# A change to a kernel

A Trainium2 kernel in raw Bass. Each change is traced through the code before it is run; then its result is given, and at the end why.

## The inputs

The reference program's inputs, by name, type and shape:

~~~text
L0_attn_a_x: float32 [8, 256, 128]
L0_attn_a_Wr: float32 [128, 128]
L0_attn_a_Wk: float32 [128, 128]
L0_attn_a_Wv: float32 [128, 128]
L0_attn_a_Wo: float32 [128, 128]
L0_attn_a_decay: float32 [128]
L0_attn_a_ln_w: float32 [128]
L0_attn_b_rotation_params: float32 [16, 8]
L0_attn_b_entangle_params: float32 [16, 8]
L0_ffn_gate_w: float32 [128, 8]
L0_ffn_gate_b: float32 [8]
L0_ffn_w1: float32 [8, 128, 256]
L0_ffn_b1: float32 [8, 256]
L0_ffn_w2: float32 [8, 256, 128]
L0_ffn_b2: float32 [8, 128]
L1_attn_a_time_decay: float32 [16, 1]
L1_attn_a_time_first: float32 [16, 1]
L1_attn_a_time_mix: float32 [1, 1, 128]
L1_attn_a_Wk: float32 [128, 128]
L1_attn_a_Wv: float32 [128, 128]
L1_attn_a_Wr: float32 [128, 128]
L1_attn_a_Wo: float32 [128, 128]
L1_attn_b_A_log: float32 [128, 16]
L1_attn_b_W_xdt: float32 [64, 128]
L1_attn_b_b_xdt: float32 [64]
L1_attn_b_W_dt: float32 [128, 64]
L1_attn_b_b_dt: float32 [128]
L1_attn_b_W_B: float32 [16, 128]
L1_attn_b_b_B: float32 [16]
L1_attn_b_W_C: float32 [16, 128]
L1_attn_b_b_C: float32 [16]
L1_attn_b_D: float32 [128]
L1_ffn_gamma: float32 [128]
L1_ffn_beta: float32 [128]
L1_ffn_w_q: float32 [2048, 128]
L1_ffn_keys: float32 [8, 32, 2, 128]
L1_ffn_key_in: float32 [1024, 128]
L1_ffn_key_out: float32 [1024, 128]
~~~

## The kernel

This version passes the check below. Parts that the changes do not touch are left out, as marked.

~~~python
import concourse.bass as bass
from concourse import mybir
from contextlib import ExitStack
F32 = mybir.dt.float32
F32R = mybir.dt.float32r
BF16 = mybir.dt.bfloat16
F16 = mybir.dt.float16
U32 = mybir.dt.uint32
ALU = mybir.AluOpType
ACT = mybir.ActivationFunctionType
AX = mybir.AxisListType
B, T, D = 8, 256, 128
N = B * T
NT = N // 128
CW = 512
NC = N // CW
BPC = CW // T
HEADS, HD = 16, 8
E, HID, TOPE = 8, 256, 2
HT = HID // 128
NS, DTR = 16, 64
PH, NK = 8, 32
TOPK = 8
NE = NK * NK
ET = NE // 128
LN_EPS, RMS_EPS, BN_EPS = 1e-5, 1e-6, 1e-5
W_STEP, W_ROWS = 32, 96
SPLITS = 7
(V_ROT, V_ENT, V_MIX, V_BDT, V_D, V_GAMMA, V_BETA, V_BXDT, V_BBC) = range(9)
def chunk(c, w=CW):
# ... lines 31 to 92 left out
def high_part(e, dst, src):
    return e.tensor_scalar(dst.bitcast(U32), src.bitcast(U32), CUT, CUT, ALU.logical_shift_right, ALU.logical_shift_left)
def product(e, out, w, x, start=True, stop=True):
    pairs = ((0, 0), (0, 1), (1, 0))
    for i, (a, b) in enumerate(pairs):
        mm = e.matmul(out, w[a], x[b], start=start and i == 0, stop=stop and i == len(pairs) - 1)
    return mm
class Kit:
    pass
def phase(nc, k):
    ctx = ExitStack()
    made = ctx.enter_context
    sems = []
    def clear():
        nc.clear_and_free_semaphores(sems)
        nc.all_engine_barrier()
    ctx.callback(clear)
    def sb(name, shape, dt=F32):
        return made(nc.sbuf_tensor(f"{name}_{k.stage}", shape, dt))
    def sem(name):
        sems.append(nc.alloc_semaphore(name=f"{name}_{k.stage}"))
        return sems[-1]
# ... lines 115 to 121 stand in the diff
    kr = t["L1_ffn_keys"].rearrange("(g h) n p c -> g (h n) p c", g=2)
    for g in range(2):
        e.dma_start(raw.keys[:, g, :, :], kr[g]).then_inc(raw.keys_loaded, 16)
    e.dma_start(raw.wq[:, :, :], t["L1_ffn_w_q"].rearrange("(s p) d -> p s d", p=128)).then_inc(raw.keys_loaded, 16)
    e.dma_start(k.key_out[:, :, :], t["L1_ffn_key_out"].rearrange("(s p) d -> p s d", p=128)).then_inc(raw.rest_loaded, 16)
    e.dma_start(k.gate_w[:, :], t["L0_ffn_gate_w"]).then_inc(raw.rest_loaded, 16)
    e.dma_start(k.gate_b[:, :], t["L0_ffn_gate_b"].rearrange("(n a) -> n a", a=1)).then_inc(raw.rest_loaded, 16)
    e.dma_start(k.A[:, :], t["L1_attn_b_A_log"]).then_inc(raw.rest_loaded, 16)
    def row(v, lo, n):
        return raw.small[v:v + 1, 0, lo:lo + n]
    for v, name in ((V_BDT, "L1_attn_b_b_dt"), (V_D, "L1_attn_b_D"), (V_GAMMA, "L1_ffn_gamma"), (V_BETA, "L1_ffn_beta")):
        e.dma_start(row(v, 0, D), t[name].rearrange("(a n) -> a n", a=1)).then_inc(raw.small_loaded, 16)
    for v, name in ((V_ROT, "L0_attn_b_rotation_params"), (V_ENT, "L0_attn_b_entangle_params")):
        e.dma_start(row(v, 0, D), t[name].rearrange("(o h) d -> o (h d)", o=1)).then_inc(raw.small_loaded, 16)
    e.dma_start(row(V_MIX, 0, D), t["L1_attn_a_time_mix"].rearrange("a b n -> (a b) n")).then_inc(raw.small_loaded, 16)
# ... lines 137 to 139 left out
    e.dma_start(raw.small[32:32 + E * HT, 0, :], t["L0_ffn_b1"].rearrange("e (s p) -> (e s) p", p=128)).then_inc(raw.small_loaded, 16)
# ... lines 141 to 143 left out
    e.dma_start(raw.small[NS:2 * NS, 3, :], t["L1_attn_b_W_C"]).then_inc(raw.small_loaded, 16)
    for r, name in ((32, "L1_attn_a_time_first"), (64, "L1_attn_a_time_decay")):
        e.dma_start(raw.by_head[r:r + 1, :], t[name].rearrange("h a -> a h")).then_inc(raw.small_loaded, 16)
    for s in range(0, W_ROWS, W_STEP):
        e.dma_start(k.b2[s:s + E, :], t["L0_ffn_b2"]).then_inc(raw.rest_loaded, 16)
class Raw:
    def __init__(self, sb, sem):
        self.w0, self.vec0 = sb("w0_nat", [128, 4, 128]), sb("vec_nat", [2, 128])
        self.w0_loaded = sem("w0_loaded")
        self.w = sb("w_nat", [128, 4, 128])
        self.key_in = sb("key_in_nat", [128, ET, D])
        self.keys = sb("keys_nat", [128, 2, 2, 128])
# ... lines 156 to 162 stand in the diff
def copy_groups(e, engine, k, groups, which, packed, done):
    for g in which:
        e.wait_ge(packed, g + 1)
        dst = groups[g]
        src = k.bank[g][:, :]
        if len(dst.shape) == 3:
            src = src.rearrange("p (a n) -> p a n", a=dst.shape[1])
        if engine == "scalar":
            e.activation(dst, src, ACT.Copy).then_inc(done, 1)
        else:
            e.tensor_copy(dst, src).then_inc(done, 1)
def setup(nc, k, t, raw):
    ctx, sb, sem = phase(nc, k)
    with ctx:
        xin = sb("xin", [128, NT, D])
# ... lines 178 to 181 left out
        with nc.Block() as block:
# ... lines 183 to 195 left out
            def _(e):
                e.memset(k.ident[:, :], 0.0).then_inc(filled, 1)
                e.memset(k.mean[:, :], 1.0 / D).then_inc(filled, 1)
# ... lines 199 to 208 left out
                e.tensor_tensor(k.centre[:, :], k.ident[:, :], k.mean[:, :], ALU.subtract).then_inc(const, 1)
# ... lines 210 to 214 left out
            def _(e):
                e.wait_ge(const, 1)
                for c in range(NC):
                    e.wait_ge(load_x[c], 16)
                    for j in range(4):
                        mm = e.transpose(k.bank[c][:, j * 128:(j + 1) * 128], xin[:, 4 * c + j, :], k.ident[:, :])
                    mm.then_inc(packed, 1)
# ... lines 222 to 224 left out
def prepare(nc, k, raw):
    ctx, sb, sem = phase(nc, k)
    with ctx:
# ... lines 228 to 235 left out
        with nc.Block() as block:
# ... lines 237 to 243 left out
            def _(e):
                e.wait_ge(raw.keys_loaded, 16 * 4)
                e.wait_ge(raw.w_loaded, 16 * 4)
                for g in range(len(groups)):
# ... lines 248 to 250 left out
                    for j in range(4):
                        mm = e.transpose(k.bank[g][:, j * 128:(j + 1) * 128], sources[g][j], k.ident[:, :])
                    mm.then_inc(packed, 1)
                e.wait_ge(copied, 1)
                for p in range(2):
                    for h in range(PH):
                        s = p * PH + h
                        mm = e.matmul(k.bank[7][:, s * NK:(s + 1) * NK], raw.wq[:, s, :],
                                      keysT[:, p, h * NK:(h + 1) * NK], start=True, stop=True)
                mm.then_inc(multiplied, 1)
            @block.scalar
            def _(e):
                copy_groups(e, "scalar", k, groups, range(1, len(groups), 2), packed, copied_act)
                e.wait_ge(multiplied, 1)
                e.activation(k.M[:, :], k.bank[7][:, :], ACT.Copy).then_inc(copied_act, 1)
# ... lines 266 to 275 left out
def store(nc, k, out):
    ctx, sb, sem = phase(nc, k)
    with ctx:
        xout = sb("xout", [128, NT, D])
        turned, copied, stored = sem("turned"), sem("copied"), sem("stored")
        outr = out.rearrange("b (s p) d -> p (b s) d", p=128)
        with nc.Block() as block:
            @block.tensor
            def _(e):
                for c in range(NC):
                    for j in range(4):
                        mm = e.transpose(k.bank[c][:, j * 128:(j + 1) * 128],
                                         k.xT[:, (4 * c + j) * 128:(4 * c + j + 1) * 128], k.ident[:, :])
                    mm.then_inc(turned, 1)
# ... lines 290 to 301 left out
def decay_attention(nc, k, t, raw):
    ctx, sb, sem = phase(nc, k)
    with ctx:
        ln = Norm(k, sem, "a0")
        dec = sb("dec", [128, 1])
        keep = sb("keep", [128, CW])
        scale = sb("scale", [128, T])
        first = sb("first", [128, T])
        clipm = sb("clipm", [128, CW])
        ksb, sr, y, ysq = sb("ksb", [128, N]), sb("sr", [128, N]), sb("y", [128, N]), sb("ysq", [128, N])
        kv = sb("kv", [128, 2, CW])
        kvm = sb("kvm", [128, 2, CW])
        state = sb("state", [128, 2, CW])
        rst2, yn = sb("rst2", [128, 2, CW]), sb("yn", [128, 2, CW])
# ... lines 316 to 322 stand in the diff
                e.wait_ge(w_cut, 1)
# ... lines 324 to 332 stand in the diff
            @block.tensor
            def _(e):
                ln.pe(e)
                e.wait_ge(raw.w0_loaded, 16 * 6)
                for j in range(4):
                    e.transpose(k.bank[7][:, j * 128:(j + 1) * 128], raw.w0[:, j, :], k.ident[:, :])
                e.transpose(k.bank[6][:, 0:2], raw.vec0[:, :], k.ident[0:2, 0:2]).then_inc(w_turned, 1)
                e.wait_ge(w_ready, 3)
                for c in range(NC):
                    e.wait_ge(ln.z_ready, c + 1)
                    if c >= 1:
                        e.wait_ge(r_ready, c)
# ... lines 345 to 361 left out
            def _(e):
                ln.act(e)
                e.wait_ge(w_ready, 1)
                e.activation(dec[:, :], k.vec0[:, 0:1], ACT.Sigmoid).then_inc(dec_ready, 1)
                for c in range(NC):
                    e.wait_ge(proj, 3 * c + 1)
                    e.activation(ksb[:, chunk(c)], k.bank[5][:, :], ACT.Copy).then_inc(k_ready, 1)
                    e.wait_ge(proj, 3 * c + 3)
                    e.activation(sr[:, chunk(c)], k.bank[4][:, :], ACT.Sigmoid).then_inc(r_ready, 1)
                for c in range(NC):
                    e.wait_ge(y_ready, c + 1)
                    e.activation(ysq[:, chunk(c)], y[:, chunk(c)], ACT.Square).then_inc(ysq_ready, 1)
                e.preload_act_table_set("natural_log_exp_and_others")
                for c in range(NC):
                    e.wait_ge(ms_ready, c + 1)
                    e.activation(k.logv[:, c % 2, :], k.bank[2 + c % 2][:, :], ACT.Ln,
                                 bias=k.eps_rms[:, 0:1]).then_inc(lg_ready, 1)
                    e.wait_ge(lg_ready, c + 1)
# ... lines 380 to 387 stand in the diff
                e.wait_ge(w_turned, 1)
                e.tensor_copy(k.vec0[:, :], k.bank[6][:, 0:2]).then_inc(w_ready, 1)
                e.tensor_copy(k.w0T[:, :, :], k.bank[7][:, :].rearrange("p (a n) -> p a n", a=4)).then_inc(w_ready, 1)
                e.wait_ge(w_ready, 2)
                e.tensor_scalar(k.w0T[:, 3, :], k.w0T[:, 3, :], k.vec0[:, 1:2], None, ALU.mult).then_inc(w_ready, 1)
                e.memset(first[:, :], 0.0).then_inc(prep, 1)
                e.wait_ge(prep, 1)
                e.memset(first[:, 0:1], 1.0).then_inc(prep, 1)
                e.wait_ge(dec_ready, 1)
                e.memset(keep[:, :], 1.0).then_inc(prep, 1)
                e.tensor_scalar(dec[:, :], dec[:, :], 1e-7, None, ALU.max).then_inc(prep, 1)
                e.wait_ge(prep, 4)
                e.tensor_scalar(keep[:, :], keep[:, :], dec[:, 0:1], None, ALU.mult).then_inc(prep, 1)
                e.wait_ge(prep, 5)
                e.tensor_tensor_scan(scale[:, :], keep[:, 0:T], first[:, :], 0.0, ALU.mult, ALU.add).then_inc(prep, 1)
                e.wait_ge(prep, 6)
                for b in range(BPC):
                    e.tensor_scalar(clipm[:, b * T:(b + 1) * T], scale[:, :], 1e10, 1.0, ALU.mult, ALU.min).then_inc(prep, 1)
                    e.memset(keep[:, b * T:b * T + 1], 0.0).then_inc(prep, 1)
                e.wait_ge(prep, 6 + 2 * BPC)
# ... lines 408 to 414 stand in the diff
                    e.tensor_tensor(kv[:, c % 2, :], k.bank[6][:, :], ksb[:, chunk(c)], ALU.mult).then_inc(kv_ready, 1)
                    e.wait_ge(kv_ready, c + 1)
                    e.tensor_tensor(kvm[:, c % 2, :], kv[:, c % 2, :], clipm[:, :], ALU.mult).then_inc(step, 1)
                    e.wait_ge(step, 2 * c + 1)
                    e.tensor_tensor_scan(state[:, c % 2, :], keep[:, :], kvm[:, c % 2, :], 0.0,
                                         ALU.mult, ALU.add).then_inc(step, 1)
                    e.wait_ge(step, 2 * c + 2)
                    e.wait_ge(r_ready, c + 1)
                    e.tensor_tensor(y[:, chunk(c)], state[:, c % 2, :], sr[:, chunk(c)], ALU.mult).then_inc(y_ready, 1)
                    if c == 0:
                        experts_apart()
# ... lines 426 to 435 left out
def mixture(nc, k):
    ctx, sb, sem = phase(nc, k)
    with ctx:
        ln = Norm(k, sem, "moe")
        top, shifted, ex = sb("top", [128, NT]), sb("shifted", [128, NT, E]), sb("ex", [128, NT, E])
        total, best = sb("total", [128, NT]), sb("best", [128, NT, 8])
        best_i, best_f = sb("best_i", [128, NT, 8], U32), sb("best_f", [128, NT, 8])
        picked, picked2 = sb("picked", [128, NT, E]), sb("picked2", [128, NT, E])
        wts = sb("wts", [128, NT, E])
        part16 = sb("part16", [128, 2, NT, E], BF16)
        part = sb("part", [128, NT, W_ROWS])
        partT, partT16 = sb("partT", [W_ROWS, N]), sb("partT16", [W_ROWS, N], BF16)
        pick = sb("pick", [W_ROWS, E, 128], BF16)
# ... lines 449 to 462 stand in the diff
        def wait(e, s, v):
            if not (isinstance(v, int) and v <= 0):
                e.wait_ge(s, v)
        def every_chunk(e, body):
            body(0)
            with e.Fori(1, NC - 1) as c:
                body(c)
            body(NC - 1)
        with nc.Block() as block:
            @block.gpsimd
            def _(e):
                e.memset(part[:, :, :], 0.0).then_inc(zeroed, 1)
                e.wait_ge(zeroed, 1)
                e.memset(pick[:, :, :], 0.0).then_inc(zeroed, 1)
                for s in range(3):
                    e.wait_ge(zeroed, s + 2)
                    e.affine_select(out=pick[:, :, :], in_=pick[:, :, :], compare_op=ALU.not_equal, fill=1.0,
                                    base=-W_STEP * s, pattern=[[-1, E], [0, 128]], channel_multiplier=1)\
                        .then_inc(zeroed, 1)
                e.wait_ge(zeroed, 5)
# ... lines 483 to 496 stand in the diff
                for c in range(NC):
                    e.wait_ge(ln.z_ready, c + 1)
                    if c >= 2:
                        e.wait_ge(gate_out, c - 1)
                    e.matmul(k.bank[GATE + c % 2][0:E, :], k.gate_w[:, :], k.zT[:, chunk(c)],
                             start=True, stop=True).then_inc(gate_mm, 1)
                def first(c, x):
                    for s in range(HT):
                        j = x * HT + s
                        wait(e, h_ready, c * JT + (j - 3))
                        if isinstance(c, int) and s == 0:
                            e.wait_ge(zh_ready, c + 1)
                            e.wait_ge(zl_ready, c + 1)
                        w = [a[:, x, s * 128:(s + 1) * 128] for a in (k.w1h, k.w1l)]
                        product(e, k.bank[j % 4][:, :], w, [a[:, bass.ds(c * CW, CW)] for a in (zh, zl)]).then_inc(hidden, 1)
                def spread(c, x):
                    wait(e, hw_ready, (c * E + x - 1) * HT)
                    e.matmul(k.bank[W0 + x % 2][:, :], pick[:, x, :], partT16[:, bass.ds(c * CW, CW)],
                             start=True, stop=True).then_inc(w_mm, 1)
                def second(c, x):
# ... lines 517 to 527 stand in the diff
                for t in range(NT):
                    mm = e.transpose(k.bank[W0][:, t * E:(t + 1) * E], gate[:, t * 128:(t + 1) * 128], k.ident[0:E, 0:E])
                mm.then_inc(logits, 1)
                for x in range(1, AHEAD):
                    first(0, x)
                e.wait_ge(split, SPLITS)
                for c in range(NC):
                    for q in range(4):
                        mm = e.transpose(k.bank[W0 + c][0:W_ROWS, q * 128:(q + 1) * 128], part[:, 4 * c + q, :], k.ident[:, :])
                    mm.then_inc(turned, 1)
                e.wait_ge(turned_act, NC)
                e.wait_ge(turned_dve, NC)
# ... lines 540 to 542 left out
                def body(c):
                    end = isinstance(c, int) and c == NC - 1
                    for x in range(E):
                        if not (end and x + AHEAD >= E):
                            first(c + (x + AHEAD) // E, (x + AHEAD) % E)
                        if not (end and x + 2 >= E):
                            spread(c + (x + 2) // E, (x + 2) % E)
                        second(c, x)
                every_chunk(e, body)
            @block.scalar
            def _(e):
                ln.act(e)
                def relu(c, x):
# ... lines 556 to 569 stand in the diff
                                 bias=k.gate_b[:, 0:1]).then_inc(gate_out, 1)
                relu(0, 0)
                e.wait_ge(g, 2)
                e.activation(ex[:, :, :], shifted[:, :, :], ACT.Exp).then_inc(ex_ready, 1)
                relu(0, 1)
                relu(0, 2)
                for c in range(NC):
                    e.wait_ge(turned, c + 1)
                    e.activation(partT16[:, chunk(c)], k.bank[W0 + c][0:W_ROWS, :], ACT.Copy).then_inc(turned_act, 1)
# ... lines 579 to 585 stand in the diff
            @block.vector
            def _(e):
                for c in range(NC):
                    ln.dve_chunk(e, c)
                    e.wait_ge(ln.z_ready, c + 1)
                    if c >= 2:
                        e.wait_ge(zl_ready, c - 1)
                    high_part(e, zcut[:, c % 2, :], k.zT[:, chunk(c)]).then_inc(zcut_ready, 1)
                    e.wait_ge(zcut_ready, c + 1)
                    e.tensor_copy(zh[:, chunk(c)], zcut[:, c % 2, :]).then_inc(zh_ready, 1)
                e.wait_ge(logits, 1)
                lg = k.bank[W0][:, 0:NT * E].rearrange("p (t x) -> p t x", x=E)
                e.tensor_reduce(top[:, :], lg, AX.X, ALU.max).then_inc(g, 1)
                e.wait_ge(g, 1)
                e.tensor_tensor(shifted[:, :, :], lg, along(top[:, :], E), ALU.subtract).then_inc(g, 1)
# ... lines 601 to 625 left out
                for s in range(3):
                    dst = part[:, :, s * W_STEP:s * W_STEP + E]
                    if s < 2:
# ... lines 629 to 631 left out
                        e.tensor_tensor(wts[:, :, :], wts[:, :, :], part16[:, s, :, :], ALU.subtract).then_inc(split, 1)
                        e.wait_ge(split, 3 * s + 3)
                    else:
                        e.tensor_copy(dst, wts[:, :, :]).then_inc(split, 1)
                for c in range(NC):
                    e.wait_ge(turned_act, c + 1)
                    e.tensor_copy(partT[:, chunk(c)], k.bank[W0 + c][0:W_ROWS, :]).then_inc(turned_dve, 1)
                def add(c):
                    e.wait_ge(expert_done, (c + 1) * E)
                    e.tensor_tensor(k.xT[:, bass.ds(c * CW, CW)], k.bank[SUM][:, :], k.xT[:, bass.ds(c * CW, CW)],
                                    ALU.add).then_inc(x_done, 1)
                def body(c):
                    for x in range(E):
                        wait(e, w_mm, c * E + x + 1)
                        for s in range(HT):
# ... lines 647 to 657 stand in the diff
                add(NC - 1)
Q_PARTS = (0, 0, 0, 1, 1, 2)
K_PARTS = (0, 1, 2, 0, 1, 0)
QK_ROWS = len(Q_PARTS) * HD
HC = HD + 1
HR = 8 * HC
MAX_ROWS = 3
def per_batch(e, step):
    step(0, 0)
    step(1, 1)
    with e.Fori(1, B // 2 - 1) as i:
        step(2 * i, 0)
# ... lines 670 to 672 left out
def head_attention(nc, k):
    ctx, sb, sem = phase(nc, k)
    with ctx:
        ln = Norm(k, sem, "hd")
        q = sb("q", [128, 2, CW])
        rest = sb("rest", [128, 2, CW])
        parts = sb("parts", [128, NC, 2, 3, CW], BF16)
# ... lines 680 to 688 left out
        recip, o = sb("recip", [128, 2 * HEADS]), sb("o", [128, 2, D])
# ... lines 690 to 701 left out
        def wait(e, s, v):
            if not (isinstance(v, int) and v <= 0):
                e.wait_ge(s, v)
        with nc.Block() as block:
            @block.sync
            def _(e):
# ... lines 708 to 737 left out
                def step(b, u):
                    ahead = not (isinstance(b, int) and b + 2 >= B)
# ... lines 740 to 742 left out
                    if not (isinstance(b, int) and b + 1 >= B):
# ... lines 744 to 749 left out
            def _(e):
# ... lines 751 to 753 left out
                for c in range(NC):
                    for w in range(2):
                        n = 2 * c + w
                        e.wait_ge(mid_ready, n + 1)
                        e.tensor_tensor(parts[:, c, w, 2, :], rest[:, n % 2, :], parts[:, c, w, 1, :],
                                        ALU.subtract).then_inc(lo_ready, 1)
# ... lines 760 to 770 left out
            def _(e):
                ln.act(e)
                def high(n):
# ... lines 774 to 776 left out
                    e.activation(parts[:, c, w, 0, :], src, ACT.Copy).then_inc(hi_ready, 1)
                high(0)
                for c in range(NC):
                    for w in range(2):
# ... lines 781 to 784 left out
                        e.activation(parts[:, c, w, 1, :], rest[:, n % 2, :], ACT.Copy).then_inc(mid_ready, 1)
                    e.wait_ge(v_turned, c + 1)
                    e.wait_ge(ones_set, 2)
                    e.activation(V[:, 4 * c:4 * c + 4, :, 0:HD].rearrange("p t h d -> p (t h) d"),
                                 k.bank[4 + c % 2].rearrange("p (a d) -> p a d", d=HD), ACT.Copy).then_inc(v_ready, 1)
                def both_out(b):
                    e.wait_ge(pv_group, (b + 1) * G2)
                    wait(e, both_turned, b)
                    e.activation(both[:, :, :], k.bank[6][0:HR, :].rearrange("p (g t) -> p g t", g=2),
                                 ACT.Copy).then_inc(both_ready, 1)
                def step(b, u):
                    for g in range(G2):
                        if g == 1 and not (isinstance(b, int) and b == 0):
# ... lines 798 to 806 left out
            def _(e):
                ln.pe(e)
                for c in range(NC):
# ... lines 810 to 812 left out
                    for j in range(4):
                        mm = e.transpose(k.bank[4 + c % 2][:, j * 128:(j + 1) * 128],
                                         k.zT[:, (4 * c + j) * 128:(4 * c + j + 1) * 128], k.ident[:, :])
                    mm.then_inc(v_turned, 1)
                e.wait_ge(v_ready, NC)
                def scores_for_max(b, u, g):
                    if g % (G1 // 2) == 0:
                        e.wait_ge(slot_loaded[u][g // (G1 // 2)], 16 * LOADS * (b // 2 + 1) if isinstance(b, int) else
# ... lines 821 to 823 left out
                    for a in range(2):
                        h = 2 * (g // 2) + a
                        mm = e.matmul(k.bank[g % 2][:, a * T:(a + 1) * T],
                                      slots[0:QK_ROWS, u, 0, h, tile * 128:(tile + 1) * 128],
                                      slots[0:QK_ROWS, u, 1, h, :], start=True, stop=True)
                    mm.then_inc(s1_ready, 1)
                def turn_max(b):
                    wait(e, max_ready, (b + 1) * G1)
                    wait(e, x_done, b - 1)
                    for s in range(2):
                        mm = e.transpose(k.bank[7][0:HEADS, s * 128:(s + 1) * 128], m[:, s, :], k.ident[:, :])
                    mm.then_inc(mt_ready, 1)
                def scores(b, u, g):
                    if g == 0:
                        e.wait_ge(max_loaded[u], 16 * MAX_ROWS * (b // 2 + 1) if isinstance(b, int) else 8 * MAX_ROWS * (b - u) + 16 * MAX_ROWS)
                    wait(e, p_ready, b * G2 + g - 1)
                    for a in range(2):
                        h = 2 * g + a
                        for j in range(2):
                            mm = e.matmul(k.psum[:, 2 + 2 * (g % 2) + a, j * T:(j + 1) * T],
                                          slots[0:QK_ROWS + MAX_ROWS, u, 1, h, j * 128:(j + 1) * 128],
                                          slots[0:QK_ROWS + MAX_ROWS, u, 0, h, :], start=True, stop=True)
                    mm.then_inc(s2_ready, 1)
                def values(b, u, g):
# ... lines 848 to 851 left out
                    for a in range(2):
                        h = 2 * g + a
                        for j in range(2):
                            mm = e.matmul(k.bank[6][0:HR, (h // 8) * T:(h // 8 + 1) * T],
# ... lines 856 to 858 left out
                    mm.then_inc(pv_group, 1)
                def turn_both(b):
                    wait(e, both_ready, b + 1)
                    wait(e, mstep, (b + 1) * 5 + 1 if not (isinstance(b, int) and b + 1 >= B) else B * 5)
                    wait(e, x_done, b)
                    for i in range(2):
                        for g in range(2):
                            mm = e.transpose(k.bank[7][:, (2 * i + g) * HR:(2 * i + g + 1) * HR],
                                             both[:, g, i * 128:(i + 1) * 128], k.ident[0:HR, 0:HR])
                    mm.then_inc(both_turned, 1)
                def turn_out(b):
                    wait(e, o_ready, b + 1)
                    for i in range(2):
                        mm = e.transpose(k.bank[7][:, i * 128:(i + 1) * 128], o[:, i, :], k.ident[:, :])
                    mm.then_inc(o_turned, 1)
# ... lines 874 to 876 left out
                def step(b, u):
                    ahead = not (isinstance(b, int) and b + 1 >= B)
                    for g in range(G2):
# ... lines 880 to 889 left out
                        if not (isinstance(b, int) and b == 0):
# ... lines 891 to 901 left out
            def _(e):
# ... lines 903 to 909 left out
                for c in range(NC):
                    if c + 1 < NC:
                        queries(c + 1)
                    for w in range(2):
# ... lines 914 to 919 left out
                        e.tensor_tensor(rest[:, n % 2, :], src, parts[:, c, w, 0, :], ALU.subtract).then_inc(rest_ready, 1)
                def maxima(b, u, between):
# ... lines 922 to 933 left out
                    if not (isinstance(b, int) and b < 2):
                        n = (b - u) if not isinstance(b, int) else b - u
# ... lines 936 to 938 left out
                    e.tensor_tensor(nrest[:, :], negm[:, :], mparts[:, u, 0, :], ALU.subtract).then_inc(mstep, 1)
# ... lines 940 to 942 left out
                    e.tensor_tensor(mparts[:, u, 2, :], nrest[:, :], mparts[:, u, 1, :], ALU.subtract).then_inc(mstep, 1)
# ... lines 944 to 958 left out
                def step(b, u):
                    if isinstance(b, int) and b == 0:
                        maxima(1, 1, lambda g: None)
                    elif isinstance(b, int) and b == B - 1:
# ... lines 963 to 969 left out
def time_mix_attention(nc, k):
    ctx, sb, sem = phase(nc, k)
    with ctx:
        ln = Norm(k, sem, "a1")
        mixed, xm = sb("mixed", [128, 2, CW]), sb("xm", [128, 2, CW])
        w = sb("w", [128, 1])
        now = sb("now", [128, 1])
        keep = sb("keep", [128, CW])
        kc, gate_r = sb("kc", [128, 2, CW]), sb("gate_r", [128, 2, CW])
        ek, kv = sb("ek", [128, 2, CW]), sb("kv", [128, 2, CW])
        en, floor = sb("en", [128, 2, CW]), sb("floor", [128, 1])
        past_k, past_kv = sb("past_k", [128, 2, CW]), sb("past_kv", [128, 2, CW])
        num, den = sb("num", [128, 2, CW]), sb("den", [128, 2, CW])
        xm_ready, mix_ready, proj, kc_ready, ek_ready, gate_ready = sem("xm_ready"), sem("mix_ready"), sem("proj"), sem("kc_ready"), sem("ek_ready"), sem("gate_ready")
        w1_ready, w_ready, prep, step, kv_ready, y_ready, o_ready, x_done = sem("w1_ready"), sem("w_ready"), sem("prep"), sem("step"), sem("kv_ready"), sem("y_ready"), sem("o_ready"), sem("x_done")
# ... lines 985 to 989 left out
        with nc.Block() as block:
# ... lines 991 to 1024 left out
            def _(e):
# ... lines 1026 to 1029 left out
                e.activation(w[:, :], w[:, :], ACT.Exp, scale=-1.0).then_inc(w_ready, 1)
                e.wait_ge(floor_set, 1)
                def mixed_in(c):
# ... lines 1033 to 1035 left out
                    e.activation(mixed[:, c % 2, :], k.zT[:, chunk(c)], ACT.Copy, scale=k.vec(V_MIX)).then_inc(mixed_ready, 1)
# ... lines 1037 to 1063 left out
            def _(e):
                ln.dve(e)
                e.wait_ge(w_ready, 1)
# ... lines 1067 to 1116 left out
def state_space(nc, k):
    ctx, sb, sem = phase(nc, k)
    with ctx:
        ln = Norm(k, sem, "ss")
        one = sb("one", [128, 1])
        xdt = sb("xdt", [DTR, 2, CW])
        v, neg = sb("v", [128, 2, CW]), sb("neg", [128, 2, CW])
        dt, dtu = sb("dt", [128, N]), sb("dtu", [128, N])
        bc, bc_rest, bc_mid = sb("bc", [2 * NS, 2, CW]), sb("bc_rest", [2 * NS, 2, CW]), sb("bc_mid", [2 * NS, 2, CW], BF16)
# ... lines 1126 to 1128 left out
        Bs, Ab, Bu = sb("Bs", [128, NC, CW]), sb("Ab", [128, NC, CW]), sb("Bu", [128, NC, CW])
        h, hc, a_now = sb("h", [128, NC, CW]), sb("hc", [128, NC, CW]), sb("a_now", [128, 2])
# ... lines 1131 to 1137 left out
        def wait(e, s, v):
            if not (isinstance(v, int) and v <= 0):
                e.wait_ge(s, v)
# ... lines 1141 to 1148 left out
        with nc.Block() as block:
            @block.gpsimd
            def _(e):
# ... lines 1152 to 1159 left out
                for c in range(NC):
                    u = c % 2
                    e.wait_ge(mid_ready, c + 1)
                    e.tensor_tensor(parts[4 * NS:6 * NS, chunk(c)], bc_rest[:, u, :], bc_mid[:, u, :], ALU.subtract).then_inc(parts_ready, 1)
# ... lines 1164 to 1172 left out
            def _(e):
# ... lines 1174 to 1203 left out
                def state(n, s):
                    end = isinstance(n, int) and n == NS - 1
                    for c in range(NC):
# ... lines 1207 to 1211 left out
                        e.matmul(k.bank[4 + c][:, :], k.ident[:, :], hc[:, c, :], start=isinstance(n, int) and n == 0,
# ... lines 1213 to 1220 left out
            def _(e):
# ... lines 1222 to 1224 left out
                def rows_in(c):
# ... lines 1226 to 1235 left out
                    e.activation(parts[0:2 * NS, chunk(c)], bc[:, u, :], ACT.Copy).then_inc(hi_ready, 1)
                def softplus(c):
# ... lines 1238 to 1242 left out
                    e.activation(bc_mid[:, u, :], bc_rest[:, u, :], ACT.Copy).then_inc(mid_ready, 1)
# ... lines 1244 to 1254 left out
                def state(n, s):
                    wait(e, a_now_ready, n + 1)
                    for c in range(NC):
# ... lines 1258 to 1260 left out
                        e.activation(Bs[:, c, :], k.bank[c % 2][:, :], ACT.Copy).then_inc(bs_ready, 1)
# ... lines 1262 to 1265 left out
            def _(e):
# ... lines 1267 to 1271 left out
                def steps_in(c):
# ... lines 1273 to 1276 left out
                    e.tensor_tensor(bc_rest[:, u, :], bc[:, u, :], parts[0:2 * NS, chunk(c)], ALU.subtract).then_inc(rest_ready, 1)
# ... lines 1278 to 1299 left out
                def state(n, s):
                    if not (isinstance(n, int) and n == NS - 1):
# ... lines 1302 to 1325 left out
PW = 256
# ... lines 1327 to 1333 left out
HI = NE // 128
def product_keys(nc, k):
    ctx, sb, sem = phase(nc, k)
    with ctx:
# ... lines 1338 to 1357 left out
        G, WG = sb("G", [128, ET, PW]), sb("WG", [128, ET, PW])
# ... lines 1359 to 1368 left out
        def wait(e, s, v):
            if not (isinstance(v, int) and v <= 0):
                e.wait_ge(s, v)
        def last(p, n=1):
            return isinstance(p, int) and p + n >= PAIRS
        def sim_use(p):
            return 2 * p if isinstance(p, int) and p < 2 else 6 * p - 8
        def gelu_use(p):
            return 6 * p + 6 - (4 if last(p) else 2 if last(p, 2) else 0)
        def loop(e, body):
            body(0)
            with e.Fori(1, PAIRS - 2) as p:
                body(p)
            body(PAIRS - 2)
            body(PAIRS - 1)
        with nc.Block() as block:
            @block.tensor
            def _(e):
# ... lines 1387 to 1394 left out
                def activations(p):
                    for t in range(4):
                        wait(e, a_used, gelu_use(p) + t - 1)
                        for j in range(2):
                            mm = e.matmul(k.bank[A0 + t % 2][:, j * PW:(j + 1) * PW],
                                          k.key_inT[:, (2 * t + j) * 128:(2 * t + j + 1) * 128],
                                          k.zT[:, bass.ds(p * PW, PW)], start=True, stop=True)
                        mm.then_inc(a_mm, 1)
                def turn(p):
# ... lines 1404 to 1407 left out
                    for i, src in enumerate((split[:, 0, :], split[:, 1, :], share[:, :, :].rearrange("p a b -> p (a b)"))):
                        mm = e.transpose(k.bank[TB][:, i * 128:(i + 1) * 128], src, k.ident[:, :])
                    mm.then_inc(turned, 1)
                def outer(p, a):
                    wait(e, oh_ready, 2 * p + a + 1)
                    wait(e, rows_ready, 2 * p + 2)
                    for q in range(2):
                        done = QUARTERS * p + 2 * a + q
                        wait(e, joined, done - 1)
                        for i in range(QW):
                            n = q * QW + i
                            at = q * QW + i
                            mm = e.matmul(k.psum[:, O0 + at // 16, (at % 16) * 4 * HI:(at % 16 + 1) * 4 * HI], onehot[:, a, :, n],
                                          rows[:, :, :, :, a * OW + n], start=True, stop=True)
                        mm.then_inc(outer_mm, 1)
                def out(p):
                    wait(e, wg_ready, 2 * p + 2)
                    wait(e, x_done, p)
                    for j in range(ET):
                        mm = e.matmul(k.bank[XB][:, 0:PW], k.key_out[:, j, :], WG[:, j, :], start=(j == 0), stop=(j == ET - 1))
                    mm.then_inc(out_mm, 1)
# ... lines 1429 to 1432 left out
                def body(p):
                    if not last(p, 2):
                        sim(p + 2)
                    activations(p)
                    outer(p, 0)
                    outer(p, 1)
                    if not last(p):
                        turn(p + 1)
                    out(p)
                loop(e, body)
            @block.scalar
            def _(e):
# ... lines 1445 to 1450 left out
                def sims_out(p):
                    wait(e, topi_ready, p)
                    for t in range(2):
                        wait(e, a_mm, sim_use(p) + t + 1)
                        e.activation(sims[:, t, :], k.bank[A0 + t][:, :], ACT.Copy).then_inc(a_used, 1)
# ... lines 1456 to 1461 left out
                def numbers(p):
                    wait(e, topi_ready, p + 1)
                    wait(e, cand_key_ready, p)
                    e.activation(topf[:, 0, :, :], topi[:, 0, :, :], ACT.Copy, scale=float(NK)).then_inc(topf_ready, 1)
                    e.activation(topf[:, 1, :, :], topi[:, 1, :, :], ACT.Copy).then_inc(topf_ready, 1)
                def positions(p):
                    wait(e, pos_ready, p + 1)
                    wait(e, hit_ready, p)
                    e.activation(posf[:, :, :].rearrange("p b a -> p a b"), pos[:, :, :], ACT.Copy).then_inc(posf_ready, 1)
# ... lines 1471 to 1474 left out
                def parts_out(p):
                    wait(e, split_i_ready, p + 1)
                    wait(e, turned, p)
                    e.activation(split[:, :, :], split_i[:, :, :], ACT.Copy).then_inc(split_ready, 1)
# ... lines 1479 to 1481 left out
                    e.activation(shareT[:, 0, :], k.bank[TB][:, 256:384], ACT.Copy).then_inc(turned_out_part, 1)
                    e.activation(highT[:, :], k.bank[TB][:, 128:256], ACT.Copy).then_inc(turned_out_part, 1)
                    e.activation(lowT[:, :], k.bank[TB][:, 0:128], ACT.Copy).then_inc(turned_out, 1)
                def highs_out(p, a):
                    for q in range(2):
# ... lines 1487 to 1489 left out
                        e.activation(high_part_of[:, q, :, :, :],
                                     k.psum[:, O0 + 2 * q:O0 + 2 * q + 2, :].rearrange("p b (n s t j) -> p s t j (b n)", s=2, t=2, j=HI)[:, 0],
                                     ACT.Copy).then_inc(high_out, 1)
                sims_out(0)
                e.activation(low_no[:, :, :], along(k.iota_f[:, :], OW), ACT.Copy).then_inc(low_made, 1)
# ... lines 1495 to 1501 left out
                def body(p):
                    if not last(p, 2):
                        sims_out(p + 2)
                    gelus(p)
                    highs_out(p, 0)
                    if not last(p):
                        exponentials(p + 1)
                    highs_out(p, 1)
                    if not last(p):
                        parts_out(p + 1)
                    if not last(p, 2):
                        numbers(p + 2)
                        positions(p + 2)
                loop(e, body)
            @block.gpsimd
            def _(e):
# ... lines 1518 to 1545 left out
                def body(p):
                    if not last(p, 2):
                        sums(p + 2)
                        keys(p + 2)
                loop(e, body)
            @block.vector
            def _(e):
# ... lines 1553 to 1566 left out
                def normalise(p):
                    wait(e, a_mm, sim_use(p - 1) + 2 if not (isinstance(p, int) and p == 0) else 0)
# ... lines 1569 to 1590 left out
                def top_sums(p):
# ... lines 1592 to 1603 left out
                    e.tensor_tensor(shifted[:, :, :], best[:, :, :], best[:, :, 0:1].broadcast_to([128, 2 * PH, 8]),
                                    ALU.subtract).then_inc(shifted_ready, 1)
# ... lines 1606 to 1636 left out
                def low_part(p):
                    wait(e, turned_out, p + 1)
                    wait(e, rows_ready, 2 * p)
                    e.tensor_tensor(shareT[:, 1, :], k.bank[TB][:, 256:384], shareT[:, 0, :], ALU.subtract).then_inc(low_share, 1)
# ... lines 1641 to 1688 left out
                def body(p):
                    if not last(p, 2):
                        normalise(p + 2)
                    low_part(p)
                    share_rows(p)
                    one_hot(p, 0)
                    if not (isinstance(p, int) and p == 0):
                        add(p - 1)
                    one_hot(p, 1)
                    if not last(p):
                        pick(p + 1)
                    join(p, 0)
                    if not last(p):
                        experts(p + 1)
                    weigh(p, 0)
                    if not last(p, 2):
                        top_keys(p + 2)
                    join(p, 1)
                    weigh(p, 1)
                    if not last(p, 2):
                        top_numbers(p + 2)
                        top_sums(p + 2)
                loop(e, body)
                add(PAIRS - 1)
def build(nc, t, out, stages):
    ctx = ExitStack()
    with ctx:
        def sb(name, shape, dt=F32):
            return ctx.enter_context(nc.sbuf_tensor(name, shape, dt))
        k = Kit()
        k.psum = ctx.enter_context(nc.psum_tensor("psum", [128, 8, CW], F32))
        k.bank = [k.psum[:, i, :] for i in range(8)]
        k.xT, k.zT = sb("xT", [128, N]), sb("zT", [128, N])
        k.ident, k.mean, k.centre = sb("ident", [128, 128]), sb("mean", [128, 128]), sb("centre", [128, 128])
        k.iota_i, k.iota_f = sb("iota_i", [128, 128], mybir.dt.int32), sb("iota_f", [128, 128])
        k.eps_ln, k.eps_rms = sb("eps_ln", [128, 1]), sb("eps_rms", [128, 1])
        k.w0T, k.w1T = sb("w0T", [128, 4, 128]), sb("w1T", [128, 4, 128])
        k.vec0 = sb("vec0", [128, 2])
# ... lines 1727 to 1733 stand in the diff
        k.vec = lambda v: k.smallT[:, 0, v:v + 1]
        k.b1 = k.smallT[:, 0, 32:32 + E * HT]
        k.w_xdtT, k.w_dtT, k.w_bcT = k.smallT[:, 1, 0:DTR], k.smallT[0:DTR, 2, :], k.smallT[:, 3, 0:2 * NS]
        k.stage = 0
        raw_ctx, raw_sb, raw_sem = phase(nc, k)
        with raw_ctx:
            raw = Raw(raw_sb, raw_sem)
            setup(nc, k, t, raw)
            k.stage = 1
            decay_attention(nc, k, t, raw)
            k.stage = 2
            prepare(nc, k, raw)
# ... lines 1746 to 1751 left out
_INS = ['L0_attn_a_x', 'L0_attn_a_Wr', 'L0_attn_a_Wk', 'L0_attn_a_Wv', 'L0_attn_a_Wo', 'L0_attn_a_decay',
        'L0_attn_a_ln_w', 'L0_attn_b_rotation_params', 'L0_attn_b_entangle_params', 'L0_ffn_gate_w',
        'L0_ffn_gate_b', 'L0_ffn_w1', 'L0_ffn_b1', 'L0_ffn_w2', 'L0_ffn_b2', 'L1_attn_a_time_decay',
# ... lines 1755 to 1758 left out
def kernel(**inputs):
# ... lines 1760 to 1769 left out
    out = nc.dram_tensor("out_0_dram", (B, T, D), _mybir.dt.float32, kind="ExternalOutput").ap()
# ... lines 1771 to 1773 left out
~~~

## The check

Each version is built for the chip and then run in the instruction-level simulator with its race detector on. The run must end, and the outputs must be finite and agree with the reference within bounds. A version can fail by a data race, a semaphore race, a deadlock, NaN or inf, wrong values, a read of memory that it has not written, or a refusal by the build. The simulator fills memory that was never written with NaN and refuses most reads of bytes that still belong to an earlier tile. The race detector takes semaphore waits and drains, with what follows from them, as order. Queue order serves between TensorE's matmuls and transposes, except in the row-tile case below; on another engine it does not order a compute instruction's write after an earlier compute instruction's read, whatever the distance. It also counts as data races, when nothing orders them, two engines on one PSUM bank and 32-partition quadrant, reads included; two matmuls from different row tiles of one tiling mode into one bank and quadrant; and two Pool instructions in which different Q7 cores both read or both write the same 16 partitions, the cores being counted from each operand's start partition. A wait on an engine's compute instruction covers its earlier compute instructions. Most reads of SBUF or PSUM bytes last written under another tensor's name are refused, padding included.

## Change 1, to the kernel above

~~~diff
--- before.py
+++ after.py
@@ -115,7 +115,8 @@
     return ctx, sb, sem
 def load_the_rest(e, t, k, raw):
     e.dma_start(raw.w1[:, :, :], t["L0_ffn_w1"].rearrange("e c h -> c e h")).then_inc(raw.experts_loaded, 16)
-    e.dma_start(raw.w2[:, :, :], t["L0_ffn_w2"].rearrange("e (s p) c -> p (e s) c", p=128)).then_inc(raw.experts_loaded, 16)
+    e.dma_start(k.w2[:, :, :, :].rearrange("p e s c -> p (e s) c"),
+                t["L0_ffn_w2"].rearrange("e (s p) c -> p (e s) c", p=128)).then_inc(raw.experts_loaded, 16)
     for j, name in enumerate(("L1_attn_a_Wk", "L1_attn_a_Wv", "L1_attn_a_Wr", "L1_attn_a_Wo")):
         e.dma_start(raw.w[:, j, :], t[name]).then_inc(raw.w_loaded, 16)
     e.dma_start(raw.key_in[:, :, :], t["L1_ffn_key_in"].rearrange("(s p) d -> p s d", p=128)).then_inc(raw.keys_loaded, 16)
@@ -156,7 +157,6 @@
         self.wq = sb("wq_nat", [128, 2 * PH, D])
         self.small = sb("small_nat", [128, 4, 128])
         self.w1, self.w1cut = sb("w1", [128, E, HID]), sb("w1cut", [128, E, HID])
-        self.w2, self.w2cut = sb("w2", [128, E * HT, D]), sb("w2cut", [128, E * HT, D])
         self.by_head = sb("by_head", [128, HEADS])
         self.w_loaded, self.keys_loaded, self.small_loaded = sem("w_loaded"), sem("keys_loaded"), sem("small_loaded")
         self.experts_loaded, self.rest_loaded = sem("experts_loaded"), sem("rest_loaded")
@@ -316,7 +316,7 @@
         dec_ready, prep, proj, k_ready, r_ready = sem("dec_ready"), sem("prep"), sem("proj"), sem("k_ready"), sem("r_ready")
         kv_ready, step, y_ready, ysq_ready, ms_ready = sem("kv_ready"), sem("step"), sem("y_ready"), sem("ysq_ready"), sem("ms_ready")
         lg_ready, rs_ready, yn_ready, o_ready, x_done = sem("lg_ready"), sem("rs_ready"), sem("yn_ready"), sem("o_ready"), sem("x_done")
-        w_cut, w_split, w2_high, w_turned, w_ready = sem("w_cut"), sem("w_split"), sem("w2_high"), sem("w_turned"), sem("w_ready")
+        w_cut, w_split, w_turned, w_ready = sem("w_cut"), sem("w_split"), sem("w_turned"), sem("w_ready")
         with nc.Block() as block:
             @block.gpsimd
             def _(e):
@@ -324,9 +324,6 @@
                 e.tensor_copy(k.w1h[:, :, :], raw.w1cut[:, :, :]).then_inc(w_split, 1)
                 e.wait_ge(w_split, 1)
                 e.tensor_tensor(k.w1l[:, :, :], raw.w1[:, :, :], raw.w1cut[:, :, :], ALU.subtract).then_inc(w_split, 1)
-                e.wait_ge(w_cut, 2)
-                e.tensor_tensor(k.w2l[:, :, :, :].rearrange("p e s c -> p (e s) c"), raw.w2[:, :, :], raw.w2cut[:, :, :],
-                                ALU.subtract).then_inc(w_split, 1)
             @block.sync
             def _(e):
                 load_the_rest(e, t, k, raw)
@@ -380,8 +377,6 @@
                     if c >= 2:
                         e.wait_ge(yn_ready, c - 1)
                     e.activation(rst2[:, c % 2, :], k.logv[:, c % 2, :], ACT.Exp, scale=-0.5).then_inc(rs_ready, 1)
-                e.wait_ge(w_cut, 2)
-                e.activation(k.w2h[:, :, :, :].rearrange("p e s c -> p (e s) c"), raw.w2cut[:, :, :], ACT.Copy).then_inc(w2_high, 1)
             @block.vector
             def _(e):
                 ln.dve(e)
@@ -408,7 +403,6 @@
                 def experts_apart():
                     e.wait_ge(raw.experts_loaded, 16 * 2)
                     high_part(e, raw.w1cut[:, :, :], raw.w1[:, :, :]).then_inc(w_cut, 1)
-                    high_part(e, raw.w2cut[:, :, :], raw.w2[:, :, :]).then_inc(w_cut, 1)
                 for c in range(NC):
                     e.wait_ge(proj, 3 * c + 2)
                     e.wait_ge(k_ready, c + 1)
@@ -449,14 +443,12 @@
         gate = sb("gate", [E, N])
         gate_mm, gate_out = sem("gate_mm"), sem("gate_out")
         zcut, zh, zl = sb("zcut", [128, 2, CW]), sb("zh", [128, N], F32R), sb("zl", [128, N], F32R)
-        h, hcut = sb("h", [128, 4, HT, CW]), sb("hcut", [128, 4, HT, CW])
-        hh, hl = sb("hh", [128, 4, HT, CW], F32R), sb("hl", [128, 4, HT, CW], F32R)
+        h = sb("h", [128, 4, HT, CW])
         zeroed, logits, g, ex_ready, split = sem("zeroed"), sem("logits"), sem("gate_step"), sem("ex_ready"), sem("split")
         turned, turned_act, turned_dve = sem("turned"), sem("turned_act"), sem("turned_dve")
         hidden, h_ready, w_mm, hw_ready = sem("hidden"), sem("h_ready"), sem("w_mm"), sem("hw_ready")
         expert_done, x_done = sem("expert_done"), sem("x_done")
-        zcut_ready, hh_ready = sem("zcut_ready"), sem("hh_ready")
-        zh_ready, zl_ready, high_ready, low_ready = sem("zh_ready"), sem("zl_ready"), sem("high_ready"), sem("low_ready")
+        zcut_ready, zh_ready, zl_ready = sem("zcut_ready"), sem("zh_ready"), sem("zl_ready")
         JT = E * HT
         AHEAD = 3
         W0, GATE, SUM = 4, 6, 6
@@ -483,14 +475,6 @@
                 for c in range(NC):
                     e.wait_ge(zcut_ready, c + 1)
                     e.tensor_tensor(zl[:, chunk(c)], k.zT[:, chunk(c)], zcut[:, c % 2, :], ALU.subtract).then_inc(zl_ready, 1)
-                def body(c):
-                    for x in range(E):
-                        for s in range(HT):
-                            wait(e, high_ready, c * JT + x * HT + s + 1)
-                            wait(e, expert_done, c * E + (x - 3))
-                            e.tensor_tensor(hl[:, x % 4, s, :], h[:, x % 4, s, :], hcut[:, x % 4, s, :],
-                                            ALU.subtract).then_inc(low_ready, 1)
-                every_chunk(e, body)
             @block.tensor
             def _(e):
                 ln.pe(e)
@@ -517,11 +501,10 @@
                     if x == 0:
                         wait(e, x_done, c)
                         e.matmul(k.bank[SUM][:, :], k.b2[:, :], partT[:, bass.ds(c * CW, CW)], start=True, stop=False)
+                    wait(e, hw_ready, (c * E + x + 1) * HT)
                     for s in range(HT):
-                        wait(e, hh_ready, c * JT + x * HT + s + 1)
-                        wait(e, low_ready, c * JT + x * HT + s + 1)
-                        mm = product(e, k.bank[SUM][:, :], [a[:, x, s, :] for a in (k.w2h, k.w2l)],
-                                     [a[:, x % 4, s, :] for a in (hh, hl)], start=False, stop=(x == E - 1 and s == HT - 1))
+                        mm = e.matmul(k.bank[SUM][:, :], k.w2[:, x, s, :], h[:, x % 4, s, :], start=False,
+                                      stop=(x == E - 1 and s == HT - 1))
                     mm.then_inc(expert_done, 1)
                 first(0, 0)
                 e.wait_ge(gate_out, NC)
@@ -556,14 +539,9 @@
                     for s in range(HT):
                         j = x * HT + s
                         wait(e, hidden, c * JT + j + 1)
-                        wait(e, low_ready, (c * E + x - 3) * HT)
+                        wait(e, expert_done, c * E + x - 3)
                         e.activation(h[:, x % 4, s, :], k.bank[j % 4][:, :], ACT.Relu,
                                      bias=k.b1[:, j:j + 1]).then_inc(h_ready, 1)
-                def round_high(c, x):
-                    for s in range(HT):
-                        wait(e, high_ready, c * JT + x * HT + s + 1)
-                        wait(e, expert_done, c * E + (x - 3))
-                        e.activation(hh[:, x % 4, s, :], hcut[:, x % 4, s, :], ACT.Copy).then_inc(hh_ready, 1)
                 for c in range(NC):
                     e.wait_ge(gate_mm, c + 1)
                     e.activation(gate[:, chunk(c)], k.bank[GATE + c % 2][0:E, :], ACT.Identity,
@@ -579,7 +557,6 @@
                 def body(c):
                     end = isinstance(c, int) and c == NC - 1
                     for x in range(E):
-                        round_high(c, x)
                         if not (end and x + AHEAD >= E):
                             relu(c + (x + AHEAD) // E, (x + AHEAD) % E)
                 every_chunk(e, body)
@@ -647,11 +624,6 @@
                             wait(e, h_ready, c * JT + x * HT + s + 1)
                             e.tensor_tensor(h[:, x % 4, s, :], k.bank[W0 + x % 2][:, :], h[:, x % 4, s, :],
                                             ALU.mult).then_inc(hw_ready, 1)
-                        for s in range(HT):
-                            wait(e, hh_ready, (c * E + x - 3) * HT)
-                            wait(e, low_ready, (c * E + x - 3) * HT)
-                            wait(e, hw_ready, c * JT + x * HT + s + 1)
-                            high_part(e, hcut[:, x % 4, s, :], h[:, x % 4, s, :]).then_inc(high_ready, 1)
                         if x == 0 and not (isinstance(c, int) and c == 0):
                             add(c - 1)
                 every_chunk(e, body)
@@ -1727,7 +1699,7 @@
         k.smallT = sb("smallT", [128, 4, 128])
         k.key_inT, k.key_out, k.M = sb("key_inT", [128, NE]), sb("key_out", [128, ET, D]), sb("M", [128, 2 * PH * NK])
         k.w1h, k.w1l = sb("w1h", [128, E, HID], F32R), sb("w1l", [128, E, HID], F32R)
-        k.w2h, k.w2l = sb("w2h", [128, E, HT, D], F32R), sb("w2l", [128, E, HT, D], F32R)
+        k.w2 = sb("w2", [128, E, HT, D])
         k.gate_w, k.gate_b, k.b2 = sb("gate_w", [128, E]), sb("gate_b", [E, 1]), sb("b2", [W_ROWS, D])
         k.A, k.qscale, k.one_minus_mix = sb("A", [128, NS]), sb("qscale", [128, 1]), sb("one_minus_mix", [128, 1])
         k.sq, k.logv, k.rstd = sb("sq", [128, 2, CW]), sb("logv", [128, 2, CW]), sb("rstd", [128, 2, CW])
~~~

### Trace

1. The hunks in the diff's order.
- `load_the_rest`: the second experts DMA now writes `k.w2`, viewed as `p (e s) c`; `raw.experts_loaded` still gets 16.
- `Raw`: `w2` and `w2cut` go.
- `decay_attention` semaphores: `w2_high` goes.
- `decay_attention` GpSimd: the wait `w_cut` 2 and the write of `k.w2l` go.
- `decay_attention` ScalarE: the wait `w_cut` 2 and the copy to `k.w2h` go.
- `experts_apart`: the second `high_part` goes, so `w_cut` ends at 1.
- `mixture` allocation: `hcut`, `hh`, `hl`, and `hh_ready`, `high_ready`, `low_ready` go.
- `mixture` GpSimd: the whole `body` loop, which incremented `low_ready`, goes.
- `second`: three products become one fp32 matmul of `k.w2` with `h`, after a wait on `hw_ready`.
- `relu`: the wait on `low_ready` becomes one on `expert_done`; `round_high` and its call go.
- VectorE: the loop that made `hcut` goes.
- `build`: `k.w2h` and `k.w2l` become `k.w2`, F32 `[128, E, HT, D]`.

2. Space and the load. `k.w2` is 8*2*128*4 = 8192 bytes per partition, against 16384 for the removed pair; the raw and mixture buffers shrink too. The DMA view `k.w2[:, :, :, :].rearrange("p e s c -> p (e s) c")` is `[128, 16, 128]`, as is the source. The bytes are written under the name `k.w2`, and `second` reads that name. Partitions remain in dim 0.

3. Is the load complete before TensorE reads it? VectorE executes `e.wait_ge(raw.experts_loaded, 16 * 2)` in chunk 0 of stage 1. Two DMAs give 32, so both must be complete. The phase then ends with `nc.all_engine_barrier()`, and `mixture` has its own later phase. This order reaches TensorE.

4. `w_cut` and `w_split`. The remaining `high_part` of `w1` raises `w_cut` to 1, and GpSimd waits for 1. `w1h` raises `w_split` to 1, which GpSimd waits for before `w1l`. Both waits for `w_cut` 2 left together with its second increment. No printed wait needs a missing count.

5. Operand legality. The new matmul takes F32 `k.w2[:, x, s, :]`, `[128, 128]`, and F32 `h[:, x % 4, s, :]`, `[128, 512]`, from SBUF. Its output is one 2 KiB PSUM bank. The Trainium skill's tensor engine page gives 128x512 as the moving limit. The group opens with `b2` at `start=True, stop=False`, continues with `start=False` and stops at x=7, s=1. Full fp32 replaces a three-product split, so precision is not reduced by dropping a term.

6. The ring of four `h` slots. Expert 4 of chunk 0 uses slot 0 again. `relu(0, 4)` waits for `expert_done` 0+4-3 = 1, so `second(0, 0)` has read slot 0. Middle trip c=1, x=3: the wait is 8, so expert 7 of chunk 0, the eighth, has left slot 3. Last trip c=3, x=7: the wait is 28, so expert 3 of chunk 3 is finished. VectorE's in-place multiply precedes that reader through `hw_ready`. Slot reuse is ordered.

7. The read of the product. For c=0, x=0 the new wait is `hw_ready` 2: both halves have been multiplied. For c=1, x=3 it is 24; for c=3, x=7 it is 64, the total of 32 experts times 2. The multiply itself waited for `h_ready`, so the ReLU write is covered. This closes the read side of `h`.

8. Could the new waits form a cycle? At x, TensorE first issues `first(x+3)`, needing ReLU through x+1; that ReLU needs `expert_done` x-2. `spread(x+2)` needs `hw_ready` (x+1)*2, the same value that `second(x)` now needs. VectorE can supply it because `spread(x)` was issued two trips earlier. At c=1, x=0 VectorE multiplies before `add(0)`, whose `expert_done` 8 comes from `second(0, 7)`; then `x_done` 1 releases `second(1, 0)`. No cycle forms.

9. What did the removed GpSimd loop order besides `h`? Before it, the same engine runs for c = 0..3:
`e.tensor_tensor(zl[:, chunk(c)], k.zT[:, chunk(c)], zcut[:, c % 2, :], ALU.subtract).then_inc(zl_ready, 1)`.
The old `second` waited for `low_ready`, whose increments came from later GpSimd instructions. Under the check, a wait on an engine's compute instruction covers its earlier compute instructions. Thus `second(0, 0)` at `low_ready` 1 covered all four `zl` writes. That cover is now gone.

10. Does `first` wait for `zl` itself? Its guard is `if isinstance(c, int) and s == 0:`, with `e.wait_ge(zl_ready, c + 1)` inside. In `body(0)`, `first(1, 0)` has an integer c and waits for 2. The loop `e.Fori(1, NC - 1)` covers c=1 and 2 with a runtime c. At c=1, x=5, `first(c + 1, 0)` reads `zl` columns 1024..1535 with no wait, since c+1 is not an integer. At c=2, x=5 the same call reads columns 1536..2047. The integer wait for 4 comes only in `body(3)`, after these reads.

11. Does another path order chunk 2? VectorE has `e.wait_ge(zl_ready, c - 1)` for c >= 2: at c=2 it needs 1, at c=3 it needs 2. That carries only `zl` chunks 0 and 1 through `split` and `turned_dve`. The printed ScalarE code has no `zl_ready` wait. `hw_ready`, `h_ready` and `x_done` come from VectorE and ScalarE and bring no later GpSimd tick. `zh` is different: VectorE writes all four chunks before its `split` increments, so TensorE's `split` wait covers it. The uncovered writes are `zl` chunks 2 and 3.

12. Lines 540 to 542, on TensorE just before `body`, are left out; a wait for `zl_ready` 4 there would decide the matter. No printed line supplies one. On the printed lines, GpSimd's write of `zl` chunk 2 and TensorE's read at c=1 have no order. By time the write will most likely have landed, so NaN or wrong values are less likely than a race report.

13. Remaining places. `spread` reads `pick`, written by GpSimd before `zl`; `first(0, 0)` waits for `zl_ready` 1, which covers it. Banks 0-3 keep their `h_ready` guard, banks 4-5 their `hw_ready` guard, and bank 6 its `x_done` guard. Removing `hcut` leaves no printed reader of that name.

14. Weighing. The load, the slot ring and the counts hold. The fault followed to its end is the lost indirect order from GpSimd's later `zl` writes to the runtime-c `first`, in SBUF. The forecast is a data race on `zl`, first met in the dynamic loop at c=1, x=5, with the reservation of the three unseen lines.

Verdict before the run: it fails with a data race (chance of passing: 30 in 100).

### Result

The version failed with a data race.

~~~text
RaceCondition: Single-core race (core 0)
READ(zl_3) without proper synchronization with prior op WRITE(zl_3) which is Pool instruction #27, but this READ is only synchronized with Pool instructions through #26.
Prior Instruction I-588 :  PL TensorTensor wait:S[zcut_ready_3]>=3 out=[dt.float32r@zl_3_set+1024:[[2048, 128], [1, 512]]] in=[dt.float32@zT_set+1024:[[2048, 128], [1, 512]], dt.float32@zcut_3_set:[[1024, 128], [1, 512]]] op=AluOpType.subtract  update:S[zl_ready_3]++1
Current Instruction I-950 :  PE Matmult out=[dt.float32@psum_set:[[4096, 128], [1, 512]]] in=[dt.float32r@zl_3_set:R[PE_tmp_948][[2048, 128], [1, 512]], dt.float32r@w1h_set:[[2048, 128], [1, 128]]] start_tensor_calc=False stop_tensor_calc=False tile_size=(128, 128) tile_position=(0, 0) 
~~~

## Trying a fix

Steps 9 to 11 found this fault. Pool #27, which waits for `zcut_ready_3` 3 and writes `zl_3` from column 1024, is chunk 2; cover through #26 is chunk 1. The reader, I-950, is the `w1h` by `zl` product with a register-held column. TensorE needs `zl_ready` 4 before `body`.

~~~diff
--- before.py
+++ after.py
@@ -521,4 +521,5 @@
                 e.wait_ge(turned_act, NC)
                 e.wait_ge(turned_dve, NC)
+                e.wait_ge(zl_ready, NC)
                 e.wait_ge(zeroed, 5)
                 spread(0, 0)
~~~

The wait counts all four `zl` writes before any runtime-c `first`. It needs no later TensorE work: those writes need VectorE's `zcut_ready`, raised before its `split` steps, which TensorE has already waited for. So no cycle is added, and the count 4 is exact. `zh` is covered by `turned_dve`. The remaining risk is a second fault hidden in the loop, such as a left-out line that leaned on the removed waits; the printed slots and banks are guarded. Chance of passing: 89 in 100.

The patched version passed the check.

The run confirms that `zl_ready` 4 ahead of `body` closes the order and that the check finds no second fault behind it; the patched version was not run on a chip. It cures the fault. "TensorE needs `zl_ready` 4 before `body`" is stricter than the reads require: the first runtime-c reads, of chunk 1, are covered by the integer wait for 2; 3 is needed before the read of chunk 2 at c=1, x=5, and 4 before that of chunk 3 at c=2, x=5. The overlap of `body(0)` with the last two writes is given up; the guard in `first` is another place to mend.

## Why change 1 failed

The deciding rule is the check's: semaphore waits give order, and a wait on an engine's compute instruction covers its earlier compute instructions. Before the change, `second` waited for `low_ready`, raised by Pool after all its `zl` writes. The Trainium skill's architecture overview says that engines synchronize only through semaphores, so a chip has the same unordered access; the write probably lands long before, so stale data there is possible but not run.

The trace in hindsight. Steps 9 to 11 decided it, and they hold: the lost `low_ready` cover, the integer-only guard, and no other printed path for `zl` chunks 2 and 3. Recounted: `first(c + 1, 0)` falls at x=5 since x + 3 = 8; the integer wait reaches 2 before the dynamic loop; VectorE's `zl_ready` waits reach 1 and 2; ring waits 1, 8 and 28 and `hw_ready` 2, 24 and 64 agree.

Step 12 rested on TensorE's left-out lines; the message's limit settles that they hold no wait covering chunk 2. The patched version's pass supports the closings on `k.w2`, the `h` ring and deadlock within the check.

To carry over. When a removed wait also covered earlier accesses by the engine it waited on, find each access that must follow them and check that a remaining wait, its own or one on a chain that leads to it, orders it for runtime loop indices as well as integer ones.
